# A change to a kernel

A Trainium2 kernel in raw Bass. Each change is traced through the code before it is run; then its result is given, and at the end why.

## The inputs

From the reference program:

~~~python
kernel_name = 'mk_seq_preln_d2_jaxref_r8_30d22e'
~~~

The reference program's inputs, by name, type and shape:

~~~text
L0_attn_x: float32 [8, 512, 128]
L0_attn_W_pe: float32 [8, 62]
L0_attn_b_pe: float32 [62]
L0_attn_stt_energy: float32 [1, 16, 1, 31]
L0_attn_W_fc: float32 [128, 128]
L0_attn_gamma: float32 [128]
L0_attn_beta: float32 [128]
L0_ffn_w_gate: float32 [352, 128]
L0_ffn_w_up: float32 [352, 128]
L0_ffn_w_down: float32 [128, 352]
L1_attn_qkv_w: float32 [128, 384]
L1_attn_qkv_b: float32 [384]
L1_attn_qn_scale: float32 [8]
L1_attn_qn_bias: float32 [8]
L1_attn_kn_scale: float32 [8]
L1_attn_kn_bias: float32 [8]
L1_attn_ttt_gate: float32 [128, 512]
L1_attn_ttt_val: float32 [128, 512]
L1_attn_ttt_proj: float32 [512, 128]
L1_attn_proj_w: float32 [128, 128]
L1_attn_proj_b: float32 [128]
L1_ffn_Wg: float32 [128, 8]
L1_ffn_bg: float32 [8]
L1_ffn_W1: float32 [8, 128, 512]
L1_ffn_b1: float32 [8, 512]
L1_ffn_W2: float32 [8, 512, 128]
L1_ffn_b2: float32 [8, 128]
~~~

## The kernel

This version passes the check below. Parts that the changes do not touch are left out, as marked.

~~~python
from contextlib import ExitStack
import numpy as np
import concourse.bass as bass
from concourse import mybir
F32 = mybir.dt.float32
I32 = mybir.dt.int32
BF16 = mybir.dt.bfloat16
U32 = mybir.dt.uint32
U16 = mybir.dt.uint16
ALU = mybir.AluOpType
ACT = mybir.ActivationFunctionType
AX = mybir.AxisListType
P = 128
# ... lines 14 to 16 left out
        self.sem, self.unit, self.credit = sem, unit, credit
    def at(self, count):
        return count * self.unit + self.credit * self.unit
    def again(self, total):
        return Signal(self.sem, self.unit, self.credit + total)
def build(nc, L0_attn_x, L0_attn_W_pe, L0_attn_b_pe, L0_attn_stt_energy, L0_attn_W_fc, L0_attn_gamma,
# ... lines 23 to 26 left out
    NB, L, D = L0_attn_x.shape
    T = NB * L
    NT = T // P
    TPB = L // P
# ... lines 31 to 33 left out
    HG = 4
# ... lines 35 to 39 left out
    with ExitStack() as ctx:
        def sb(name, *shape, dt=F32):
            return ctx.enter_context(nc.sbuf_tensor(name, list(shape), dt))
        def signal(name, unit=1, credit=0):
# ... lines 44 to 50 left out
        X = sb("X", P, NT, D)
# ... lines 52 to 77 left out
        def view(at, *shape, dt=None):
            n = int(np.prod(shape))
            v = arena[:, at:at + n]
            if dt is not None:
                v = v.bitcast(dt)
            if len(shape) == 1:
                return v
            names = "abcdef"[:len(shape)]
            return v.rearrange(f"p ({' '.join(names)}) -> p {' '.join(names)}",
                               **{n: s for n, s in zip(names[1:], shape[1:])})
# ... lines 88 to 104 left out
        BL = 32
        NBL = L // BL
        WIN = 2 * BL
        GW = NBL * WIN
        FIRST_TAP = BL - PAD
        assert KP == BL and HG * BL == P and HD * HG == BL and FIRST_TAP >= 0
# ... lines 111 to 138 left out
        assert o + 4 * 9 * P <= 30000, o + 4 * 9 * P
        TURN, DYN, GATE, FCB, ACC = 0, (1, 4), (2, 5), 3, (6, 7)
        WQB = (1, 2, 4)
        band_dram = nc.dram_tensor("band_scratch", (NB * NG * P * GW,), F32, kind="Internal").ap()
# ... lines 143 to 197 left out
        assert o4 + 6 * QN <= 30000
# ... lines 199 to 236 left out
        NE = L1_ffn_W1.shape[0]
        VN = view(2 * T // P * D, NT, D + NE)
        VN_END = 2 * T // P * D + NT * (D + NE)
        SQ = view(VN_END, NT, 2 * D)
        o5 = VN_END + 2 * T // P * D
# ... lines 242 to 259 left out
        assert o5 <= 30000, o5
# ... lines 261 to 270 left out
        k_dram = nc.dram_tensor("k_scratch", (NB, P, L), F32, kind="Internal").ap()
        kT_dram = nc.dram_tensor("kT_scratch", (NB, D, L), F32, kind="Internal").ap()
        qT_dram = nc.dram_tensor("qT_scratch", (NB, D, L), F32, kind="Internal").ap()
# ... lines 274 to 298 left out
        GRAD_SCALE = 2.0 / (T * D)
# ... lines 300 to 313 left out
        assert 4 * L + 12 * HID <= 2 * T // P * D
# ... lines 315 to 335 left out
        assert o7 <= 30000, o7
# ... lines 337 to 364 left out
        TOPK = 2
        ROUTE_PREFIX = 15
        CAP = -(-(12 * T * TOPK) // (10 * NE))
        FCH = FF // P
        CT = -(-CAP // P)
# ... lines 370 to 376 left out
        NEK = TOPK * NE
# ... lines 378 to 380 left out
        before = sb("before", P, P)
        REGION = NE * CAP
        ROWS = TOPK * REGION
        RW = D + 3
        FR, ZR = 19, 15
        fill = view(25500, FR, RW)
        zeros = view(25500 + FR * RW, ZR * RW)
        assert o7 <= 25500
        XR = view(17000, NT, RW)
        o9 = 17000 + NT * RW
        RS, CS, PS = 7, 12, 5
        GL = view(o9, TPB, NE)
        o9 += TPB * NE
        NA = TOPK * NT
# ... lines 395 to 398 left out
        gs = view(o9, 13, TPB)
        ge = view(o9 + 13 * TPB, 3, TPB, NE)
        o9 += 13 * TPB + 3 * TPB * NE
        gk = view(o9, 4, TPB, NEK)
        gr = view(o9 + 4 * TPB * NEK, NEK)
        gp = view(o9 + 4 * TPB * NEK + NEK, TPB, TOPK)
        o9 += 4 * TPB * NEK + NEK + TPB * TOPK
        ROW = view(o9, 12, NT)
        g_stats = view(o9 + 12 * NT, TPB, 6)
        o9 += 12 * NT + TPB * 6
        assert o9 <= 30000
        run = sb("run", P, NEK)
        second_at = sb("second_at", P, NE * CT)
        minus_half = sb("minus_half", P, TPB)
        powers = sb("powers", P, 3, TPB)
        gates_apart = signal("gates_apart")
        put_at = sb("put_at", P, NA, dt=U32)
        buf_dram = nc.dram_tensor("expert_in_scratch", (ROWS, RW), F32, kind="Internal").ap()
        rt = {"raw": xT5_mm.again(NB), "lx": xT5_ready.again(NB), "logits": res_ready.again(NB), "apart": logits_shifted,
              "gated": e_exp.again(NB * NG + NT), "step": fp4_step.again(9 + 4 * NB), "prefix_mm": wqT_mm.again(2),
# ... lines 419 to 429 stand in the diff
        filled = band_in[2].again(HG * NB)
        scattered = signal("scattered", 16)
        o10 = 0
        W1_l = view(o10, 2, FF)
        W2_l = view(o10 + 2 * FF, 2, FCH, D)
        o10 += 4 * FF
        bn_l = view(o10, 2, CT, RW)
        o10 += 2 * CT * RW
        b2_l = view(o10, 2, CT, RW)
        o10 += 2 * CT * RW
        y_at = view(o10, 2, CT, dt=U32)
        o10 += 2 * CT
        y_part, y_gate = view(o10, 2, CT), view(o10 + 2 * CT, 2, CT)
        o10 += 4 * CT
        bT = view(o10, CT * P)
        o10 += CT * P
        hE = view(o10, FCH, CT * P)
        o10 += FCH * CT * P
# ... lines 448 to 455 stand in the diff
        b1_s = sb("b1_s", P, 2, FCH)
# ... lines 457 to 462 stand in the diff
        ex = {"b1s": rt["lx"].again(3), "b1_mm": wfcT_mm.again(1), "b1": silu_ready.again(NT), "tr": hqT_mm.again(NT), "bT": hqT_ready.again(NT),
              "h_mm": qkv_mm.again(NT), "gelu": sig_ready.again(NB * NG), "y_mm": down_tile.again(NT), "y": v_biased.again(NT)}
        row_split = ex["tr"].again(3)
        w_load = [kT_saved[s].again(NB // 2) for s in range(2)]
        PIECES = [(4 * q, min(4 * q + 4, CT)) for q in range(3)]
        bn_load = [qT_saved[s].again(NB // 2) for s in range(2)]
        yo_put = [signal(f"yo_put{s}", 16) for s in range(3)]
        YO_BASE, ISSUED = (1, 1, 0), (TPB, TPB, CT - 2 * TPB)
        at_ready = qk_biased.again(NT)
        at_summed = sum_sq_ready.again(NB)
        merged = k_ready
        YO_FIRST = 1
        Y0_AFTER = (1, 0)
        y_scaled = scanned.again(NB)
        piece_in = [x_first.again(1), band_in[0].again(HG * NB), band_in[1].again(HG * NB)]
        piece_merged = diag_ready.again(NB)
        def by_tiles(engine, body):
            body(0, 0)
            body(1, 1)
            with engine.Fori(0, 3) as i:
                for c in range(2, 10):
                    body(8 * i + c, c)
            for n in range(26, NT):
                body(n, n)
        def layernorm_stats(src, n0, n1):
            for n in range(n0, n1):
                nc.vector.bn_stats(stats[:, n, :], src[:, n, :]).then_inc(ln["stats"].sem, ln["stats"].unit)
        CHAIN_OF = {0: 1, 1: 2}
        STEPS_BEFORE = {0: 0, 1: 11}
        lot_steps = [22]
        LOTS = [(0, 24), (0, 16), (24, 32), (16, 32), (0, 24), (24, 32)]
        GN_FIRST, LN_FIRST, GN_LAST, LN_LAST, LN3_FIRST, LN3_LAST = range(6)
        assert NT == 32 and NB == 8
        def layernorm_ve(dve, r, eps, n0=0, n1=NT):
            dve.wait_ge(ln["stats"].sem, ln["stats"].at(n1))
            base = STEPS_BEFORE[r]
            mean_e, m2_e, mean_o, m2_o = (stats[:, n0:n1, f] for f in (1, 2, 4, 5))
            t0, t1, t2, t3, mu, v_e = (t[:, n0:n1] for t in (rs0, rs1, rs2, rs3, mean, ve))
# ... lines 501 to 649 left out
        assert TPB == 4
# ... lines 651 to 717 left out
        XB = X[:].rearrange("p (b c) d -> p b (c d)", b=NB)
        XNB = XN[:].rearrange("p (b c) d -> p b (c d)", b=NB)
        @block.sync
        def _(sp):
            x_v = L0_attn_x.rearrange("b (p c) d -> p b (c d)", c=TPB)
            for (lo, hi), landed in zip(X_PARTS, (x_first, x_in[0], x_in[1])):
                sp.dma_start(XB[:, lo:hi, :], x_v[:, lo:hi, :]).then_inc(landed.sem, landed.unit)
# ... lines 725 to 754 left out
            def band_load(b, g):
# ... lines 756 to 758 left out
                for j in range(HG):
                    at = j * BL * GW
                    rows_ = band_rows(b, g)[at:at + BL * (GW - 1)].rearrange("(p x) -> p x", p=BL)
                    skewed = bass.AP(rows_.tensor, rows_.offset, [[GW - 1, BL], [1, GW]])
                    sp.dma_start(landed_w[j * BL:(j + 1) * BL, g, :], skewed).then_inc(band_in[g].sem, band_in[g].unit)
            for b in range(NB):
                for g in range(NG):
                    band_save(b, g)
                    if g:
                        band_load(b, g - 1)
                band_load(b, NG - 1)
            def save(dram, staged, ready, saved, g):
                sp.wait_ge(ready.sem, ready.at(g + 1))
                sp.dma_start(dram[g:g + 1].rearrange("g p t -> (g p) t"), staged[:, g % 2, :]).then_inc(saved[g % 2].sem, saved[g % 2].unit)
            def fill_rows():
                sp.wait_ge(fill_made.sem, fill_made.at(4))
                n_filled = 0
                for r0 in range(0, REGION // (P * ZR) * P * ZR, P * ZR):
                    sp.dma_start(buf_dram[r0:r0 + P * ZR, :].rearrange("(p r) w -> p (r w)", p=P), zeros[:, 0:ZR * RW]).then_inc(filled.sem, filled.unit)
                    n_filled += 1
                rest = REGION % (P * ZR)
                sp.dma_start(buf_dram[REGION - rest:REGION, :].rearrange("(p r) w -> p (r w)", r=2), zeros[0:rest // 2, 0:2 * RW]).then_inc(filled.sem, filled.unit)
                n_filled += 1
                for r0 in range(REGION, REGION + REGION // (P * FR) * P * FR, P * FR):
                    sp.dma_start(buf_dram[r0:r0 + P * FR, :].rearrange("(p r) w -> p (r w)", p=P), fill.rearrange("p r w -> p (r w)")).then_inc(filled.sem, filled.unit)
# ... lines 784 to 790 stand in the diff
                    sp.dma_start(kT_l[:, s, :], kT_dram[bass.ds(g, 1)].rearrange("g p t -> (g p) t")).then_inc(k_load[s].sem, k_load[s].unit)
                    sp.wait_ge(tt["gV"].sem, tt["gV"].at(r * NT + (g - 1) * TPB))
                    sp.dma_start(k_l[:, s].rearrange("p c d -> p (c d)"), k_dram[bass.ds(g, 1)].rearrange("g p t -> (g p) t")).then_inc(k_load[s].sem, k_load[s].unit)
                if r:
                    for g in range(NB):
                        load_k(g, g % 2)
                        if g == 1:
                            fill_rows()
                else:
                    def saved_k(g):
                        sp.wait_ge(kT_saved[g % 2].sem, kT_saved[g % 2].at(g // 2 + 1))
                        sp.wait_ge(k_saved[g % 2].sem, k_saved[g % 2].at(g // 2 + 1))
                        load_k(g, g % 2)
                    for g in range(NB + 1):
                        if g < NB:
                            save(kT_dram, kTs, kT_ready, kT_saved, g)
                            save(qT_dram, qTs, qT_ready, qT_saved, g)
                        if g:
                            save(k_dram, kBs, kB_ready, k_saved, g - 1)
                        if g == 4:
                            sp.wait_ge(kqT_mm.sem, kqT_mm.at(4))
                            saved_k(0)
                            saved_k(1)
                    for g in range(2, NB):
                        saved_k(g)
                    for s in range(2):
                        sp.wait_ge(qT_saved[s].sem, qT_saved[s].at(NB // 2))
            sp.wait_ge(tt["gV"].sem, tt["gV"].at(STEPS * NT))
            def load_q(g, s):
                sp.wait_ge(f_ab.sem, f_ab.at((g - 1) * HC))
# ... lines 821 to 827 stand in the diff
                load_q(g, g % 2)
            sp.wait_ge(f_hr.sem, f_hr.at(NB * HC))
            sp.wait_ge(f_o.sem, f_o.at(NB))
            def load_w(e, s):
                sp.wait_ge(ex["y_mm"].sem, ex["y_mm"].at((e - 1) * 3))
                sp.dma_start(W1_l[:, s:s + 1, :], L1_ffn_W1[bass.ds(e, 1)].rearrange("e d f -> d e f")).then_inc(w_load[s].sem, w_load[s].unit)
                sp.dma_start(W2_l[:, s], L1_ffn_W2[bass.ds(e, 1)].rearrange("e (c p) d -> p (e c) d", p=P)).then_inc(w_load[s].sem, w_load[s].unit)
            def load_rows(e, s):
                sp.wait_ge(at_ready.sem, at_ready.at(e - 1))
                sp.sem_inc(waited.sem, 1)
                sp.wait_ge(merged.sem, merged.at(e - 1))
                sp.sem_inc(waited.sem, 1)
                full = (CT - 1) * P
                for k, dst in ((0, bn_l), (1, b2_l)):
                    rows = buf_dram[bass.ds(e * CAP + k * REGION, CAP), :]
                    sp.dma_start(dst[:, s, 0:CT - 1, :], rows[0:full, :].rearrange("(c p) d -> p c d", p=P)).then_inc(bn_load[s].sem, bn_load[s].unit)
                    sp.dma_start(dst[0:CL, s, CT - 1, :], rows[full:CAP, :]).then_inc(bn_load[s].sem, bn_load[s].unit)
            def turn_rows(e):
                sp.wait_ge(row_split.sem, row_split.at(3 * e))
                sp.sem_inc(waited.sem, 1)
                for q, (c0, c1) in enumerate(PIECES):
                    sp.dma_start_transpose(rowT_halves[:, c0 * P:c1 * P].bitcast(U16).rearrange("p (b t) -> p b t", t=P),
                                           row_halves[:, c0 * P:c1 * P].bitcast(U16)).then_inc(row_turned[q].sem, row_turned[q].unit)
            load_w(0, 0)
            load_w(1, 1)
            sp.wait_ge(scattered.sem, scattered.at(NA))
            for q, (c0, c1) in enumerate(PIECES):
                for k, dst in ((0, bn_l), (1, b2_l)):
                    rows = buf_dram[k * REGION:k * REGION + CAP, :]
                    whole = min(c1, CT - 1)
                    sp.dma_start(dst[:, 0, c0:whole, :], rows[c0 * P:whole * P, :].rearrange("(c p) d -> p c d", p=P)).then_inc(piece_in[q].sem, piece_in[q].unit)
                    if c1 == CT:
                        sp.dma_start(dst[0:CL, 0, CT - 1, :], rows[(CT - 1) * P:CAP, :]).then_inc(piece_in[q].sem, piece_in[q].unit)
            load_rows(1, 1)
            turn_rows(1)
            with sp.Fori(0, NE // 2 - 1) as i:
                for s in range(2):
                    load_rows(2 * i + s + 2, s)
                    load_w(2 * i + s + 2, s)
                    turn_rows(2 * i + s + 2)
            BQ = NB // NQ
# ... lines 869 to 880 stand in the diff
        @block.gpsimd
        def _(pool):
            pool.iota(inv_count[:], [[1, L]], base=1, channel_multiplier=0, allow_small_or_imprecise_dtypes=True).then_inc(made.sem, made.unit)
            pool.memset(head_rows[:], 0.0).then_inc(zeroed.sem, zeroed.unit)
            pool.memset(ident[:], 0.0).then_inc(made.sem, made.unit)
            pool.memset(own_head[:], 1.0).then_inc(made.sem, made.unit)
            pool.memset(ones[:], 1.0).then_inc(made.sem, made.unit)
            for w in (w_dyn, w_gate):
                pool.memset(w[:].rearrange("p g (j k) -> p (g j) k", k=KP)[:, :, K:], 0.0)
            pool.wait_ge(made.sem, made.at(3))
            pool.affine_select(out=ident[:], in_=ident[:], compare_op=ALU.not_equal, fill=1.0, base=0,
                                        pattern=[[-1, P]], channel_multiplier=1).then_inc(made2.sem, made2.unit)
            pool.affine_select(out=own_head[:], in_=own_head[:], compare_op=ALU.is_ge, fill=0.0, base=0,
                                        pattern=[[-HD, H]], channel_multiplier=1).then_inc(made2.sem, made2.unit)
            pool.wait_ge(made2.sem, made2.at(2))
            pool.affine_select(out=own_head[:], in_=own_head[:], compare_op=ALU.is_ge, fill=0.0, base=HD - 1,
                                        pattern=[[HD, H]], channel_multiplier=-1).then_inc(made2.sem, made2.unit)
            for q in range(8):
                pool.memset(ci_diag.rearrange("p s g i j d -> p (s g i j d)")[:, q * L:(q + 1) * L], 0.0).then_inc(conv_zero.sem, conv_zero.unit)
            pool.memset(least_scale[:], -(2.0 ** 22) * 1e-12)
# ... lines 901 to 927 left out
            pool.iota(place_base[:, NE:], [[CAP, NE]], base=REGION + CAP - 1, channel_multiplier=0, allow_small_or_imprecise_dtypes=True).then_inc(rt_made.sem, rt_made.unit)
# ... lines 929 to 934 left out
            pool.dma_start(w_proj[:, 0:D], L1_attn_proj_w).then_inc(yo_put[0].sem, yo_put[0].unit)
            pool.dma_start(b_proj[:], L1_attn_proj_b.partition_broadcast(P)).then_inc(yo_put[1].sem, yo_put[1].unit)
# ... lines 937 to 1049 left out
            def between_tiles(r, n):
                if r == 0:
                    if n == 26:
                        pool.memset(fill[:, 0:10, :], 0.0).then_inc(fill_made.sem, fill_made.unit)
                    elif n == 27:
                        pool.memset(fill[:, 10:FR, :], 0.0).then_inc(fill_made.sem, fill_made.unit)
                    elif n == 28:
                        pool.wait_ge(fill_made.sem, fill_made.at(2))
                        pool.iota(fill[:, :, D], [[0, FR]], base=T, channel_multiplier=0, allow_small_or_imprecise_dtypes=True).then_inc(fill_made.sem, fill_made.unit)
# ... lines 1059 to 1064 left out
            for r in range(STEPS):
# ... lines 1066 to 1078 left out
                if r == 0:
                    pool.wait_ge(shift_ready.sem, shift_ready.at(3 + LN3_LAST))
                    pool.wait_ge(v_biased.sem, v_biased.at(NT))
                    pool.wait_ge(yo_put[1].sem, yo_put[1].at(YO_FIRST))
# ... lines 1083 to 1091 left out
            pool.iota(XR[:, :, D], [[L, NB], [1, TPB]], base=0, channel_multiplier=TPB, allow_small_or_imprecise_dtypes=True).then_inc(ns["ident"].sem, ns["ident"].unit)
            pool.wait_ge(ns["ident"].sem, ns["ident"].at(2))
            def scatter(a):
                pool.indirect_dma_start(
                    out=buf_dram, out_offset=bass.IndirectOffsetOnAxis(ap=put_at[:, a:a + 1], axis=0),
                    in_=XR[:, a // TOPK, :], in_offset=None, bounds_check=last_row, oob_is_err=False).then_inc(scattered.sem, scattered.unit)
            pool.wait_ge(filled.sem, filled.at(N_FILLED))
            GA = TPB * TOPK
            last_row = pool.to_reg(ROWS - 1)
            for g in range(1, NB + 2):
                if g <= NB:
                    pool.wait_ge(rt["ve"].sem, rt["ve"].at(g))
                    pool.tensor_tensor(out=powers[:, 2, :], in0=powers[:, 0, :], in1=powers[:, 1, :], op=ALU.pow).then_inc(rt["inv"].sem, rt["inv"].unit)
                if g >= 2:
                    pool.wait_ge(rt["gated"].sem, rt["gated"].at(g - 1))
                    pool.wait_ge(rt["xn"].sem, rt["xn"].at(g - 1))
                    pool.wait_ge(rt["put"].sem, rt["put"].at(g - 1))
                    for a in range((g - 2) * GA, (g - 1) * GA):
                        scatter(a)
            last_pair = pool.to_reg(TOPK * T - 1)
# ... lines 1112 to 1118 stand in the diff
                    pool.indirect_dma_start(
                        out=to, out_offset=bass.IndirectOffsetOnAxis(ap=y_at[0:r, s, j:j + 1], axis=0),
                        in_=yo[0:r, q, j % 4, :], in_offset=None, bounds_check=bound, oob_is_err=False).then_inc(yo_put[q].sem, yo_put[q].unit)
        @block.scalar
        def _(act):
            by_head = bass.AP(L0_attn_W_pe.tensor, L0_attn_W_pe.offset, [[0, H], [2 * K, HD], [1, 2 * K]])
            act.dma_start(w_pe[:], by_head).then_inc(first_in.sem, first_in.unit)
            act.dma_start(w_fc[:], L0_attn_W_fc).then_inc(wfc_in.sem, wfc_in.unit)
            layernorm_root(act, 0, 0, FIRST_TILES)
            act.wait_ge(shift_ready.sem, shift_ready.at(1))
            def normalised(b):
                if not 0 <= b < NB:
                    return
                if b == FIRST_TILES // TPB:
                    act.wait_ge(shift_ready.sem, shift_ready.at(2))
                for n in range(b * TPB, (b + 1) * TPB):
                    nc.scalar.activation(XN[:, n, :], X[:, n, :], ACT.Identity, bias=shift[:, n:n + 1], scale=rstd[:, n:n + 1]).then_inc(ln["out"].sem, ln["out"].unit)
            def gate(b, g):
                if not 0 <= b < NB:
                    return
# ... lines 1139 to 1165 left out
            def diagonal(b):
# ... lines 1167 to 1173 left out
                for j in range(HG):
                    rows_ = slice(j * BL, (j + 1) * BL)
                    ins = nc.scalar.activation(ci_diag[rows_, b % 2, :, :, j, :], ci_rows[rows_, :].rearrange("p (i g d) -> p g i d", i=NBL, g=NG), ACT.Copy)
# ... lines 1177 to 1260 left out
            def summed_down(g):
                act.wait_ge(down_tile.sem, down_tile.at((g + 1) * TPB))
                nc.scalar.activation(XB[:, g, :], bank[DOWN][:], ACT.Copy).then_inc(x2_ready.sem, x2_ready.unit)
# ... lines 1264 to 1438 left out
                    scaled_tokens(g - 1)
            def scaled_rows(e, s, q):
                act.wait_ge(ex["y"].sem, ex["y"].at(3 * e + q + 1))
                for j in range(4 * q, min(4 * q + 4, CT)):
                    r = P if j < CT - 1 else CL
                    nc.scalar.activation(yo[0:r, q, j % 4, :], yo[0:r, q, j % 4, :], ACT.Copy, scale=y_gate[0:r, s, j:j + 1]).then_inc(y_scaled.sem, y_scaled.unit)
            act.wait_ge(ex["b1"].sem, ex["b1"].at(1))
            def expert(e, s):
                act.wait_ge(ex["y_mm"].sem, ex["y_mm"].at(e * 3))
                act.wait_ge(ex["b1s"].sem, ex["b1s"].at(e + 1))
                for z, (q, c) in enumerate(ROW_ORDER):
                    at, w = QS[q]
                    act.wait_ge(ex["h_mm"].sem, ex["h_mm"].at(e * FCH * 3 + z + 1))
                    nc.scalar.activation(hE[:, c, at:at + w], bank[2 + z % 3][:, 0:w], ACT.Gelu_apprx_tanh,
                                         bias=b1_s[:, s, c:c + 1]).then_inc(ex["gelu"].sem, ex["gelu"].unit)
                    if (q, c) == Y0_AFTER:
                        scaled_rows(e, s, 0)
                for q in (1, 2):
                    scaled_rows(e, s, q)
            for e in range(NE):
# ... lines 1459 to 1465 stand in the diff
            pe.wait_ge(made2.sem, made2.at(1))
            pe.wait_ge(made.sem, made.at(4))
            def turn(b):
                if not 0 <= b < NB:
                    return
                pe.wait_ge(ln["out"].sem, ln["out"].at((b + 1) * TPB))
                if b:
                    pe.wait_ge(scanned.sem, scanned.at(b))
                for j in range(TPB):
                    m = nc.tensor.transpose(bank[TURN][:].rearrange("d (p j) -> d j p", j=TPB)[:, j, :], XN[:, b * TPB + j, :], ident[:])
                m.then_inc(turned.sem, turned.unit)
            def energy_parts(b, g):
                if not 0 <= b < NB:
                    return
                n = NG * b + g
                pe.wait_ge(averaged.sem, averaged.at(b + 1))
                if n >= 2:
                    pe.wait_ge(sig_ready.sem, sig_ready.at(n - 1))
                    pe.wait_ge(dyn_ready.sem, dyn_ready.at(n - 1))
                nc.tensor.matmul(bank[DYN[g % 2]][:], w_dyn[:, g, :], ciT[:, b % 2, :], start=True, stop=True)
                nc.tensor.matmul(bank[GATE[g % 2]][:], w_gate[:, g, :], ciT[:, b % 2, :], start=True, stop=True).then_inc(gates.sem, gates.unit)
            def convolve(b, g):
# ... lines 1488 to 1494 left out
                rows_ = slice(g * BL, (g + 1) * BL)
                for z, i in enumerate([*range(0, NBL, 2), *range(1, NBL, 2)]):
                    t0, t1 = i * BL, min((i + 2) * BL, L)
                    m = nc.tensor.matmul(bank[ACC[b % 2]][rows_, t0:t1], ci_diag[:, b % 2, g, i].rearrange("p j d -> p (j d)"),
# ... lines 1499 to 1620 left out
            def turn_kq(g):
                pe.wait_ge(unit_ready.sem, unit_ready.at(g + 1))
                for part, (at_, to, done) in enumerate(((D, 6, kT_ready), (0, 7, qT_ready))):
                    if g:
                        pe.wait_ge(done.sem, done.at(g))
                    for j in range(TPB):
                        m = nc.tensor.transpose(bank[to][:, j * P:(j + 1) * P], QK[:, g * TPB + j, at_:at_ + D], ident[:])
# ... lines 1628 to 1654 left out
            for r in range(STEPS):
# ... lines 1656 to 1772 left out
                if r == 0:
                    for i in range(2):
                        pe.wait_ge(yo_put[i].sem, yo_put[i].at(YO_FIRST))
# ... lines 1776 to 1802 left out
            def projection_weights():
                pe.wait_ge(ns["upd"].sem, ns["upd"].at(3 * STEPS))
                pe.wait_ge(yo_put[0].sem, yo_put[0].at(YO_FIRST))
# ... lines 1806 to 1863 left out
            def expert(e, i, s, last=False):
                pe.wait_ge(w_load[s].sem, w_load[s].at(2 * (i + 1)))
                for z, (q, c) in enumerate(ROW_ORDER):
                    at, w = QS[q]
                    if c == 0:
                        pe.wait_ge(ex["bT"].sem, ex["bT"].at(3 * e + q + 1))
                    pe.wait_ge(ex["gelu"].sem, ex["gelu"].at(e * FCH * 3 + z + 1 - 3))
                    mm(bank[2 + z % 3][:, 0:w], W1_l[:, s, c * P:(c + 1) * P], bT[:, at:at + w]).then_inc(ex["h_mm"].sem, ex["h_mm"].unit)
                    if (q, c) == Y0_AFTER:
                        pe.wait_ge(ex["gelu"].sem, ex["gelu"].at(e * FCH * 3 + FCH))
                        out_rows(e, s, 0)
                    if (q, c) == (2, 0) and last:
                        pe.wait_ge(ex["gelu"].sem, ex["gelu"].at(e * FCH * 3 + 2 * FCH))
                        out_rows(e, s, 1)
                for q in (2,) if last else (1, 2):
                    pe.wait_ge(ex["gelu"].sem, ex["gelu"].at(e * FCH * 3 + (q + 1) * FCH))
                    out_rows(e, s, q)
# ... lines 1881 to 1888 left out
            with pe.Fori(0, NE // 2 - 1) as i:
                for s in range(2):
                    expert(2 * i + s, i, s)
            expert(NE - 2, NE // 2 - 1, 0)
            expert(NE - 1, NE // 2 - 1, 1, last=True)
            pe.wait_ge(ex["bT"].sem, ex["bT"].at(3 * NE))
        @block.vector
        def _(dve):
# ... lines 1897 to 2000 left out
            def first_sum(b):
                dve.wait_ge(xbeta_ready.sem, xbeta_ready.at(b + 1))
                dve.wait_ge(gamma_applied.sem, gamma_applied.at(b + 1))
                nc.vector.tensor_tensor(XB[:, b, :], XNB[:, b, :], XB[:, b, :], ALU.add).then_inc(x1_ready.sem, x1_ready.unit)
# ... lines 2005 to 2234 left out
            def moments(g):
                base = RS * g
                dve.wait_ge(f_o.sem, f_o.at(g + 1))
                tiles = slice(g * TPB, (g + 1) * TPB)
                TT(X[:, tiles, :], quarter[:, :, 0:D], X[:, tiles, :], ALU.add).then_inc(x3_ready.sem, x3_ready.unit)
                if g == 0:
                    dve.wait_ge(rt["lx"].sem, rt["lx"].at(3))
                TT(GL, quarter[:, :, D:D + NE], router_x[:, tiles, :], ALU.add).then_inc(rt["raw"].sem, rt["raw"].unit)
# ... lines 2243 to 2273 left out
            def choices(g):
                tiles, cs, base = slice(g * TPB, (g + 1) * TPB), rt["choice"], CS * g
                lg, best, pr2 = LG[:, tiles, :], ROW[:, 0, tiles], ge[:, 2]
# ... lines 2277 to 2291 left out
                TT(OHK[:, tiles, 0:NE], ge[:, 1], wide(gs[:, 10, :], TPB), ALU.is_equal).then_inc(cs.sem, cs.unit)
                dve.wait_ge(cs.sem, cs.at(base + 6))
                v.scalar_tensor_tensor(out=pr2, in0=OHK[:, tiles, 0:NE], scalar=-1e30, in1=lg, op0=ALU.mult, op1=ALU.add).then_inc(cs.sem, cs.unit)
# ... lines 2295 to 2306 left out
                TT(OHK[:, tiles, NE:], ge[:, 1], wide(gs[:, 11, :], TPB), ALU.is_equal).then_inc(cs.sem, cs.unit)
                dve.wait_ge(cs.sem, cs.at(base + 12))
                v.tensor_reduce(gr, OHK[:, tiles, :].rearrange("p c e -> p e c"), AX.X, ALU.add).then_inc(rt["index"].sem, rt["index"].unit)
            def gates_of(g):
                tiles = slice(g * TPB, (g + 1) * TPB)
                dve.wait_ge(gates_apart.sem, gates_apart.at(g + 1))
                v.tensor_scalar(XR[:, tiles, D + 1], XR[:, tiles, D + 2], -0.5, 0.5, ALU.mult, ALU.add).then_inc(rt["gated"].sem, rt["gated"].unit)
# ... lines 2314 to 2321 left out
            def places(g):
                tiles, ps, base = slice(g * TPB, (g + 1) * TPB), rt["place"], PS * g
                oh = OHK[:, tiles, :]
# ... lines 2325 to 2334 left out
                v.tensor_copy(put_at[:, g * TPB * TOPK:(g + 1) * TPB * TOPK], gp.rearrange("p c k -> p (c k)")).then_inc(rt["put"].sem, rt["put"].unit)
# ... lines 2336 to 2344 left out
                        if c == 1 and g >= 2:
                            positions_read(g - 2)
                            places(g - 2)
                            gates_of(g - 2)
                        if c == 3 and g:
                            normalise_tokens(g - 1)
                        dve.wait_ge(f_sr.sem, f_sr.at(z + 1))
                        if c == 0:
                            dve.wait_ge(f_o.sem, f_o.at(g + 1 - 2))
                        TT(f_h[:, s, c, :], f_s[:, z % FRING, :], bank[2 * (z % FRING) + 1][:], ALU.mult).then_inc(f_hr.sem, f_hr.unit)
                else:
                    positions_read(g - 2)
                    places(g - 2)
                    gates_of(g - 2)
                    if g == NB:
                        normalise_tokens(g - 1)
                if 1 <= g <= NB:
                    choices(g - 1)
            step = rs.again(RS * NB)
            dve.wait_ge(rt["counted"].sem, rt["counted"].at(1))
# ... lines 2365 to 2370 stand in the diff
                    r = P if j < CT - 1 else CL
                    ins = v.scalar_tensor_tensor(out=bn_l[0:r, s, j, :], in0=b2_l[0:r, s, j, :], scalar=second_at[0:r, bass.ds(e * CT + j, 1)],
                                                 in1=bn_l[0:r, s, j, :], op0=ALU.mult, op1=ALU.add)
                ins.then_inc(merged.sem, merged.unit)
                dve.wait_ge(merged.sem, merged.at(e + 1))
            def halves(x, c0, c1):
                return x[:, c0 * P:c1 * P].bitcast(U16).rearrange("p (u k) -> p u k", u=2)
            def split_rows(s, q):
                c0, c1 = PIECES[q]
                v.tensor_copy(halves(row_halves, c0, c1).rearrange("p u (c d) -> p u c d", d=D),
                              bn_l[:, s, c0:c1, 0:D].bitcast(U16).rearrange("p c (d u) -> p u c d", u=2)).then_inc(row_split.sem, row_split.unit)
            def rows_ready(e, q):
                c0, c1 = PIECES[q]
                dve.wait_ge(row_turned[q].sem, row_turned[q].at(e))
                dve.wait_ge(ex["h_mm"].sem, ex["h_mm"].at((e - 1) * FCH * 3 + (q + 1) * FCH))
                v.tensor_copy(bT[:, c0 * P:c1 * P].bitcast(U16).rearrange("p (k u) -> p u k", u=2),
                              halves(rowT_halves, c0, c1)).then_inc(ex["bT"].sem, ex["bT"].unit)
            def bias_ready(e, s):
                v.tensor_copy(b1_s[:, s, :], b1_T[:, bass.ds(e * FCH, FCH)]).then_inc(ex["b1s"].sem, ex["b1s"].unit)
            def biased(e, s, q):
                dve.wait_ge(ex["y_mm"].sem, ex["y_mm"].at(3 * e + q + 1))
                dve.wait_ge(yo_put[q].sem, yo_put[q].at(YO_BASE[q] + ISSUED[q] * e))
                if q < 2:
                    TT(yo[:, q], bank[5 + q][:].rearrange("p (c d) -> p c d", d=D),
                                  b2_b[:, bass.ds(e, 1), :].to_broadcast([P, TPB, D]), ALU.add).then_inc(ex["y"].sem, ex["y"].unit)
# ... lines 2396 to 2406 stand in the diff
                    v.scalar_tensor_tensor(out=y_at[:, s, full], in0=second_at[:, bass.ds(e * CT, CT - 1)], scalar=float(T),
                                           in1=bn_l[:, s, full, D], op0=ALU.mult, op1=ALU.add)
                    v.scalar_tensor_tensor(out=y_at[0:CL, s, rest], in0=second_at[0:CL, bass.ds(e * CT + CT - 1, 1)], scalar=float(T),
                                           in1=bn_l[0:CL, s, rest, D], op0=ALU.mult, op1=ALU.add)
                dve.wait_ge(at_summed.sem, at_summed.at(e + 1))
                TT(y_gate[:, s, full], y_part[:, s, full], bn_l[:, s, full, D + 1], ALU.add)
                TT(y_gate[0:CL, s, rest], y_part[0:CL, s, rest], bn_l[0:CL, s, rest, D + 1], ALU.add).then_inc(at_ready.sem, at_ready.unit)
                dve.wait_ge(at_ready.sem, at_ready.at(e + 1))
                biased(e, s, 0)
                if not last:
# ... lines 2417 to 2427 stand in the diff
                        split_rows(s, q)
            dve.wait_ge(ex["b1"].sem, ex["b1"].at(1))
            def merge_piece(q):
                c0, c1 = PIECES[q]
                dve.wait_ge(piece_in[q].sem, piece_in[q].at(4 if c1 == CT else 2))
                for j in range(c0, c1):
                    r = P if j < CT - 1 else CL
                    ins = v.scalar_tensor_tensor(out=bn_l[0:r, 0, j, :], in0=b2_l[0:r, 0, j, :], scalar=second_at[0:r, j:j + 1],
                                                 in1=bn_l[0:r, 0, j, :], op0=ALU.mult, op1=ALU.add)
                ins.then_inc(piece_merged.sem, piece_merged.unit)
            def piece_ready(q):
                w = (PIECES[q][1] - PIECES[q][0]) * P if q < 2 else P + CL
                dve.wait_ge(ex["tr"].sem, ex["tr"].at(q + 1))
                v.tensor_copy(bT[:, q * 512:q * 512 + w], bank[q % 2][:, 0:w]).then_inc(ex["bT"].sem, ex["bT"].unit)
            merge_piece(0)
            merge_piece(1)
            v.tensor_copy(b1_s[:, 0, :], b1_T[:, 0:FCH]).then_inc(ex["b1s"].sem, ex["b1s"].unit)
            piece_ready(0)
            merge_piece(2)
            piece_ready(1)
            piece_ready(2)
            dve.wait_ge(piece_merged.sem, piece_merged.at(3))
            v.memset(y_part[:, 0, :], 0.0).then_inc(merged.sem, merged.unit)
            dve.wait_ge(merged.sem, merged.at(1))
            merge(1, 1, 4)
            for q in range(3):
                split_rows(1, q)
# ... lines 2455 to 2472 stand in the diff
        'L1_attn_qn_scale', 'L1_attn_qn_bias', 'L1_attn_kn_scale', 'L1_attn_kn_bias', 'L1_attn_ttt_gate',
        'L1_attn_ttt_val', 'L1_attn_ttt_proj', 'L1_attn_proj_w', 'L1_attn_proj_b', 'L1_ffn_Wg', 'L1_ffn_bg',
        'L1_ffn_W1', 'L1_ffn_b1', 'L1_ffn_W2', 'L1_ffn_b2']
_OUTS = [((8, 512, 128), 'float32')]
def kernel(**inputs):
    import numpy as _np
    import concourse.bacc as _bacc
    from concourse import mybir as _mybir
    from concourse.bass_utils import run_bass_kernel_spmd as _run
    nc = _bacc.Bacc("TRN2", target_bir_lowering=False, num_devices=1)
    arrays, args = {}, []
    for name in _INS:
        a = _np.ascontiguousarray(inputs[name])
        arrays[f"in_{name}_dram"] = a
        args.append(nc.dram_tensor(f"in_{name}_dram", a.shape, _mybir.dt.from_np(a.dtype), kind="ExternalInput").ap())
    for i, (shape, dtype) in enumerate(_OUTS):
        dt = _mybir.dt.from_np(_np.dtype(dtype))
        args.append(nc.dram_tensor(f"out_{i}_dram", shape, dt, kind="ExternalOutput").ap())
    build(nc, *args)
    r = _run(nc, [arrays], core_ids=[0])
    got = tuple(r.results[0][f"out_{i}_dram"] for i in range(len(_OUTS)))
    return got[0]
~~~

## The check

Each version is built for the chip and then run in the instruction-level simulator with its race detector on. The run must end, and the outputs must be finite and agree with the reference within bounds. A version can fail by a data race, a semaphore race, a deadlock, NaN or inf, wrong values, a read of memory that it has not written, or a refusal by the build. The simulator fills memory that was never written with NaN and refuses most reads of bytes that still belong to an earlier tile.

## Change 1, to the kernel above

~~~diff
--- before.py
+++ after.py
@@ -419,11 +419,13 @@
               "choice": x_level.again(2 * NB), "place": nrm_step.again(7 * NB), "scale": unit_ready.again(NB),
               "index": wq_ready.again(5), "ve": ln["ve"].again(8), "inv": ln["std"].again(8),
               "xn": ln["out"].again(3 * NT), "put": q_scaled, "counted": q_ready}
-        N_FILLED = 6 + REGION // (P * FR) + 1 + 3
+        N_FILLED = 6 + REGION // (P * FR) + 1 + 4
         pair_dram = nc.dram_tensor("pair_rows_scratch", (TOPK * T, D), F32, kind="Internal").ap()
         last_dram = nc.dram_tensor("last_rows_scratch", (T, D), F32, kind="Internal").ap()
+        seventh_dram = nc.dram_tensor("seventh_rows_scratch", (T, D), F32, kind="Internal").ap()
         pair_rows = view(17000, TOPK, NB, TPB * D)
-        last_rows = view(17000 + TOPK * NB * TPB * D, NB, TPB * D)
+        last_rows = pair_rows[:, 0]
+        seventh_rows = view(17000 + TOPK * NB * TPB * D, NB, TPB * D)
         assert 17000 + (TOPK + 1) * NB * TPB * D <= 30000
         fill_made = signal("fill_made")
         rt_made = signal("rt_made")
@@ -448,8 +450,9 @@
         yo = view(o10, 3, TPB, D)
         o10 += 3 * TPB * D
         assert o10 <= 17000, o10
-        row_halves = view(22000, CT * P)
-        rowT_halves = view(22000 + CT * P, CT * P)
+        row_halves = view(o10, CT * P)
+        assert o10 + CT * P <= 17000
+        rowT_halves = view(17000 + TOPK * NB * TPB * D, CT * P)
         row_turned = [k_load[0].again(NB * STEPS), k_load[1].again(NB * STEPS), q_load[0].again(NB // 2)]
         b1_n = sb("b1_n", NE * FCH, P)
         b1_T = sb("b1_T", P, NE * FCH)
@@ -457,6 +460,8 @@
         b2_b = sb("b2_b", P, NE, D)
         NQ = 4
         pair_in = [band_saved[q].again(NB) for q in range(NQ)]
+        seventh_in = [pair_in[q].again(TOPK) for q in range(NQ)]
+        N_SUMS = TOPK * NQ + NQ
         last_in = [x_in[0].again(1), x_in[1].again(1), band_in[3].again(HG * NB), first_in.again(N_FIRST),
                    *(row_turned[q].again(NE - 1) for q in range(3)), q_load[1].again(NB // 2)]
         x_summed = x1_ready.again(NB)
@@ -784,7 +789,7 @@
                     n_filled += 1
                 rest = REGION % (P * FR)
                 sp.dma_start(buf_dram[ROWS - rest:, :], fill[0:rest, 0, :]).then_inc(filled.sem, filled.unit)
-                assert rest <= P and n_filled + 1 + 3 == N_FILLED
+                assert rest <= P and n_filled + 1 + 4 == N_FILLED
             for r in range(STEPS):
                 def load_k(g, s):
                     sp.wait_ge(tt["b"].sem, tt["b"].at(r * NT + (g - 1) * TPB))
@@ -821,7 +826,7 @@
                 sp.dma_start(qT_l[:, s, :], qT_dram[bass.ds(g, 1)].rearrange("g p t -> (g p) t")).then_inc(q_load[s].sem, q_load[s].unit)
             load_q(0, 0)
             load_q(1, 1)
-            for rows_ in (pair_dram[0:T], pair_dram[T:2 * T], last_dram):
+            for rows_ in (pair_dram[0:T], pair_dram[T:2 * T], seventh_dram, last_dram):
                 sp.dma_start(rows_.rearrange("(p r) d -> p (r d)", p=P).rearrange("p (a k) -> p a k", k=1024),
                              zeros[:, 0:1024].unsqueeze(1).to_broadcast([P, T // P * D // 1024, 1024])).then_inc(filled.sem, filled.unit)
             for g in range(2, NB):
@@ -869,12 +874,18 @@
             pair_v = pair_dram.rearrange("(k b p c) d -> k p b (c d)", k=TOPK, b=NB, c=TPB)
             last_v = last_dram.rearrange("(b p c) d -> p b (c d)", b=NB, c=TPB)
             for q in range(3):
-                sp.wait_ge(yo_put[q].sem, yo_put[q].at(YO_BASE[q] + ISSUED[q] * (NE - 1)))
+                sp.wait_ge(yo_put[q].sem, yo_put[q].at(YO_BASE[q] + ISSUED[q] * (NE - 2)))
             for q in range(NQ):
                 for k in range(TOPK):
                     sp.dma_start(pair_rows[:, k, q * BQ:(q + 1) * BQ, :], pair_v[k, :, q * BQ:(q + 1) * BQ, :]).then_inc(pair_in[q].sem, pair_in[q].unit)
+            seventh_v = seventh_dram.rearrange("(b p c) d -> p b (c d)", b=NB, c=TPB)
+            for q in range(3):
+                sp.wait_ge(yo_put[q].sem, yo_put[q].at(YO_BASE[q] + ISSUED[q] * (NE - 1)))
+            for q in range(NQ):
+                sp.dma_start(seventh_rows[:, q * BQ:(q + 1) * BQ, :], seventh_v[:, q * BQ:(q + 1) * BQ, :]).then_inc(seventh_in[q].sem, seventh_in[q].unit)
             for q in range(3):
                 sp.wait_ge(yo_put[q].sem, yo_put[q].at(YO_BASE[q] + ISSUED[q] * NE))
+            sp.wait_ge(x_summed.sem, x_summed.at(TOPK * NQ))
             for b in range(NB):
                 sp.dma_start(last_rows[:, b, :], last_v[:, b, :]).then_inc(last_in[b].sem, last_in[b].unit)
             sp.wait_ge(stored.sem, stored.at(NB))
@@ -1112,7 +1123,10 @@
             last_token = pool.to_reg(T - 1)
             for e in range(NE):
                 s = e % 2
-                to, bound = (pair_dram, last_pair) if e < NE - 1 else (last_dram, last_token)
+                if e < NE - 2:
+                    to, bound = pair_dram, last_pair
+                else:
+                    to, bound = seventh_dram if e == NE - 2 else last_dram, last_token
                 for j in range(CT):
                     q, r = j // 4, P if j < CT - 1 else CL
                     pool.wait_ge(y_scaled.sem, y_scaled.at(CT * e + j + 1))
@@ -1459,7 +1473,7 @@
                 expert(e, e % 2)
             o_v = out.rearrange("b (p c) d -> p b (c d)", c=TPB)
             for b in range(NB):
-                act.wait_ge(x_summed.sem, x_summed.at(TOPK * NQ + b + 1))
+                act.wait_ge(x_summed.sem, x_summed.at(N_SUMS + b + 1))
                 act.dma_start(o_v[:, b, :], XB[:, b, :]).then_inc(stored.sem, stored.unit)
         @block.tensor
         def _(pe):
@@ -2365,6 +2379,13 @@
             over = second_at[:].rearrange("p (e c) -> p e c", c=CT)
             TT(over, slot_at[:].unsqueeze(1).to_broadcast([P, NE, CT]), bank[7][:, 0:NE].unsqueeze(2).to_broadcast([P, NE, CT]), ALU.is_ge).then_inc(step.sem, step.unit)
             dve.wait_ge(step.sem, step.at(1))
+            BQ = NB // NQ
+            def pairs_added(q):
+                tiles = slice(q * BQ, (q + 1) * BQ)
+                dve.wait_ge(pair_in[q].sem, pair_in[q].at(TOPK))
+                TT(XB[:, tiles, :], XB[:, tiles, :], pair_rows[:, 0, tiles, :], ALU.add).then_inc(x_summed.sem, x_summed.unit)
+                dve.wait_ge(x_summed.sem, x_summed.at(TOPK * q + 1))
+                TT(XB[:, tiles, :], XB[:, tiles, :], pair_rows[:, 1, tiles, :], ALU.add).then_inc(x_summed.sem, x_summed.unit)
             def merge(e, s, loads):
                 dve.wait_ge(bn_load[s].sem, bn_load[s].at(loads))
                 for j in range(CT):
@@ -2396,11 +2417,11 @@
                 else:
                     TT(yo[:, q, 0:1, :], bank[5 + q][:, 0:D].unsqueeze(1), b2_b[:, bass.ds(e, 1), :], ALU.add)
                     TT(yo[0:CL, q, 1:2, :], bank[5 + q][0:CL, D:2 * D].unsqueeze(1), b2_b[0:CL, bass.ds(e, 1), :], ALU.add).then_inc(ex["y"].sem, ex["y"].unit)
-            def expert(e, i, s, further=True, last=False):
+            def expert(e, i, s, further=True, own=False, last=False):
                 full, rest = slice(0, CT - 1), slice(CT - 1, CT)
                 TT(y_part[:, s, full], bn_l[:, s, full, D + 2], second_at[:, bass.ds(e * CT, CT - 1)], ALU.mult)
                 TT(y_part[0:CL, s, rest], bn_l[0:CL, s, rest, D + 2], second_at[0:CL, bass.ds(e * CT + CT - 1, 1)], ALU.mult).then_inc(at_summed.sem, at_summed.unit)
-                if last:
+                if own:
                     v.tensor_copy(y_at[:, s, full], bn_l[:, s, full, D])
                     v.tensor_copy(y_at[0:CL, s, rest], bn_l[0:CL, s, rest, D])
                 else:
@@ -2417,11 +2438,16 @@
                     rows_ready(e + 1, 0)
                     rows_ready(e + 1, 1)
                     bias_ready(e + 1, 1 - s)
+                if last:
+                    pairs_added(0)
+                    pairs_added(1)
                 if further:
                     merge(e + 2, s, 4 * (i + 1 + s))
                 biased(e, s, 1)
                 if not last:
                     rows_ready(e + 1, 2)
+                else:
+                    pairs_added(2)
                 biased(e, s, 2)
                 if further:
                     for q in range(3):
@@ -2455,18 +2481,17 @@
             with dve.Fori(0, NE // 2 - 1) as i:
                 for s in range(2):
                     expert(2 * i + s, i, s)
-            expert(NE - 2, NE // 2 - 1, 0, further=False)
-            expert(NE - 1, NE // 2 - 1, 1, further=False, last=True)
-            BQ = NB // NQ
+            expert(NE - 2, NE // 2 - 1, 0, further=False, own=True)
+            expert(NE - 1, NE // 2 - 1, 1, further=False, own=True, last=True)
+            pairs_added(3)
             for q in range(NQ):
                 tiles = slice(q * BQ, (q + 1) * BQ)
-                dve.wait_ge(pair_in[q].sem, pair_in[q].at(TOPK))
-                TT(XB[:, tiles, :], XB[:, tiles, :], pair_rows[:, 0, tiles, :], ALU.add).then_inc(x_summed.sem, x_summed.unit)
-                dve.wait_ge(x_summed.sem, x_summed.at(TOPK * q + 1))
-                TT(XB[:, tiles, :], XB[:, tiles, :], pair_rows[:, 1, tiles, :], ALU.add).then_inc(x_summed.sem, x_summed.unit)
+                dve.wait_ge(seventh_in[q].sem, seventh_in[q].at(1))
+                dve.wait_ge(x_summed.sem, x_summed.at(TOPK * NQ))
+                TT(XB[:, tiles, :], XB[:, tiles, :], seventh_rows[:, tiles, :], ALU.add).then_inc(x_summed.sem, x_summed.unit)
             for b in range(NB):
                 dve.wait_ge(last_in[b].sem, last_in[b].at(1))
-                dve.wait_ge(x_summed.sem, x_summed.at(TOPK * NQ))
+                dve.wait_ge(x_summed.sem, x_summed.at(N_SUMS))
                 TT(XB[:, b, :], XB[:, b, :], last_rows[:, b, :], ALU.add).then_inc(x_summed.sem, x_summed.unit)
 _INS = ['L0_attn_x', 'L0_attn_W_pe', 'L0_attn_b_pe', 'L0_attn_stt_energy', 'L0_attn_W_fc', 'L0_attn_gamma',
         'L0_attn_beta', 'L0_ffn_w_gate', 'L0_ffn_w_up', 'L0_ffn_w_down', 'L1_attn_qkv_w', 'L1_attn_qkv_b',
~~~

### Trace

1. The diff, hunk by hunk.
- `N_FILLED` goes up by one. `seventh_dram` is new, `last_rows` becomes `pair_rows[:, 0]`, and `seventh_rows` takes the old `last_rows` place.
- `row_halves` moves to `o10`, and `rowT_halves` to 25192.
- `seventh_in[q] = pair_in[q].again(TOPK)` is new, and `N_SUMS = TOPK * NQ + NQ`.
- The fill assert follows, and the zeroing DMA loop gains `seventh_dram`.
- Sync: the pair loads wait for `NE - 2` experts and the seventh loads for `NE - 1`. The last loads also wait for `x_summed`.
- Pool: expert `NE - 2` scatters into `seventh_dram` with `last_token`.
- Scalar: the store waits use `N_SUMS`.
- Vector: `pairs_added` is new, `own` splits off from `last`, pair sums move into expert 7, and seventh sums come before the last sums.

2. Sizes. `NB=8`, `L=512`, `D=128` give T=4096, NT=32, TPB=4. "seventh" fits NE=8, so CAP=1229, CT=10, CL=77, RW=131. FF=512 is taken from the layout, since doubling it would break the old `o10 <= 17000`. NQ=4, BQ=2.

3. Does `row_halves` fit? In words: weights 2048, `bn_l` 2620 and `b2_l` 2620 give 7288. `y_at` brings 7308, the two gate views 7348, `bT` 8628, `hE` (4*1280) 13748 and `yo` (1536) 15284. Adding 1280 gives 16564, within 17000 by 436 words (1744 bytes). `seventh_rows` is 25192..29288, under 30000.

4. Is the transpose still legal? `rowT_halves`, the destination, starts at 25192*4 = 100768 bytes, a multiple of 32. `row_halves`, the source, starts at 15284*4 = 61136, which is 16 past a multiple of 32; the old 88000 was aligned. The Trainium skill's page "DMA: Bandwidth & Descriptors" lists SBUF alignment of 32 bytes for a DMA transpose without saying which side. The arena base is also unseen. This stays a risk on the build side, not a derived refusal.

5. Who else uses the moved buffers' bytes? `rowT_halves` 25192..26472 overlaps `fill` (from 25500). The fill DMAs are closed by `pool.wait_ge(filled.sem, filled.at(N_FILLED))` before any scatter, and sync waits for `scattered` before the first transpose. Some older tenants of 15284..16564 are in left-out lines. The first split, `split_rows(1, q)`, follows loads that waited for every scatter.

6. Filled count: one added DMA, one added to the constant. Sync issues it before the waits that Pool depends on. `zeros[:, 0:1024]` is 27989..29013, read before `filled` is complete, and `seventh_rows` overwrites it only at the end. This count agrees.

7. Early pair load. Could expert 5's scatter be incomplete at `YO_BASE[q] + ISSUED[q] * (NE - 2)`? For q=0 that is 1+4*6 = 25. Expert 6's piece 0 is scattered only after `biased(6, 0, 0)`, which itself waits for 25. The same holds for q=1 (25) and q=2 (0+2*6=12), so expert 6's increments cannot fill in for expert 5's. Pool no longer writes `pair_dram` for e=6, so reading it then is ordered. The destination 17000..25192 holds XR, read by finished scatters; both half buffers have left it.

8. Seventh load over `rowT_halves`. The last reader is `rows_ready(7, 2)`, in Vector's `expert(6)` before `biased(6, 0, 2)`. Sync waits for all three `yo_put` counts at seven experts (29, 29, 14), and the q=2 count comes after that `biased`, on an engine whose queue is strict FIFO. Row order is therefore safe.

9. Expert 6 indices. `own=True` copies column D, the token number, into `y_at`, with filler T beyond bound T-1. Each token goes to one expert at most once, so rows are unique. Expert 7 keeps the same form.

10. `last_rows` aliases `pair_rows[:, 0]`. The read side is closed by `sp.wait_ge(x_summed.sem, x_summed.at(TOPK * NQ))`, that is 8, reached at the second add of `pairs_added(3)`. That add needs only `pair_in`, issued earlier on sync, so no cycle forms.

11. Sum counts. Pair adds give 1..8, seventh adds 9..12, last adds 13..20. `N_SUMS`=12; the store for b waits for 13+b. Each q adds to its own tiles, and the wait for 8 precedes the seventh adds. For last adds the wait is 12. These counts hold.

12. Semaphores of the loads. `pair_in[q]` is `band_saved[q].again(8)`. With a unit of 16 and base B, the two pair loads raise it to B+32. `seventh_in[q]` is the same semaphore, going to B+48. Vector waits for B+32 in `pairs_added(q)`. Can the seventh load's increments be present before that wait is met?

13. Trace for q=0. Sync issues eight pair loads after the counts 25, 25, 12, then waits only for `yo_put` at 29, 29, 14. No sync wait names `pair_in` or `x_summed` before the seventh loads. The `yo_put` counts come from expert 6: Vector `biased(6, ...)`, Scalar scaling, Pool scatter. None of these waits for a pair load. The first Vector wait on `pair_in[0]` is in `expert(7)`, after `biased(7, 1, 0)`, which itself waits for `yo_put[0]` 29. So the seventh load can be issued with both pair loads unfinished and before Vector's wait is met.

14. Does issuing all three from sync order them? The skill's DMA page says completion is not FIFO per issuing engine, and that two DMAs in flight sharing a semaphore can let a wait pass early. B+32 can be made of part of the pair increments and part of the seventh's. Vector could then read `pair_rows` before they land. For q=3 it is the same: `pairs_added(3)` is after expert 7, with the seventh loads likelier still to have been issued.

15. Is this different from the waits nearby? `load_rows` waits for `merged` and `at_ready` of the previous expert before raising `bn_load` again, and `load_w` waits for `y_mm`. The eight last loads have `last_in` on other semaphores. Of these loads, only the seventh loads raise a semaphore with a pending wait on a smaller value. In time, expert 6 separates the two loads by much work, so values would likely be right. The ordering is still only timing.

16. Weighing. Counts, capacities, aliases and indices close. What remains is the shared `band_saved[q]` semaphore, where a wait for B+32 faces 48 unordered increments on every schedule, and the 16-byte source offset of the transpose, whose rule is unclear. The first is derived from printed lines, so the forecast is that the race detector reports a semaphore race at the `pair_in` wait; a pass remains possible if it treats one queue's DMAs as completing in order.

Verdict before the run: it fails with a semaphore race (chance of passing: 36 in 100).

### Result

The version failed with a semaphore race.

~~~text
SemaphoreRace: DVE (I-11479) waits for semaphore $135 band_saved0 >= 160, which can be met by SP (I-644) (incremented it to 144), SP (I-645) (incremented it to 160) and also by SP (I-645) (incremented it to 160), SP (I-655) (incremented it to 176): on hardware the wait may pass after either.
~~~

## Trying a fix

Steps 12 to 14 found it: Vector's wait for `band_saved0 >= 160` is `pair_in[0].at(TOPK)`. SP's I-644 and I-645 are the pair loads, and I-655, reaching 176, is the seventh load. Sync must see both pair loads land before raising each `band_saved[q]` again.

~~~diff
--- before.py
+++ after.py
@@ -883,4 +883,5 @@
                 sp.wait_ge(yo_put[q].sem, yo_put[q].at(YO_BASE[q] + ISSUED[q] * (NE - 1)))
             for q in range(NQ):
+                sp.wait_ge(pair_in[q].sem, pair_in[q].at(TOPK))
                 sp.dma_start(seventh_rows[:, q * BQ:(q + 1) * BQ, :], seventh_v[:, q * BQ:(q + 1) * BQ, :]).then_inc(seventh_in[q].sem, seventh_in[q].unit)
             for q in range(3):
~~~

Each seventh increment now follows both increments that Vector's wait counts, so 160 can only mean that the pair loads landed. All four semaphores get the wait. No cycle forms, since the pair loads are issued earlier on sync. Counts and space stay the same. The remaining risk is a hidden fault: the moved `row_halves` over older tenants in left-out lines, or its 16-byte source offset. A pass is likely. Chance of passing: 85 in 100.

The patched version passed the check.

The run confirms that the added wait removes the semaphore race and that no second fault stops the check; the patched version was not run on a chip. The patch cures the fault. It gives up the overlap of each seventh load with the pair loads of its own `q`, and sync also holds back later seventh loads. Separate, already consumed semaphores for `seventh_in` would also do.

## Why change 1 failed

The Trainium skill's DMA page gives the rule: completion is not FIFO per issuing engine, and two in-flight DMAs on one semaphore can pass a wait early. Before the change the same pair wait stood, but nothing later raised `band_saved`. A chip could be harmed: `pair_rows` may be read before it lands (not run).

The trace in hindsight. The forecast was right; steps 12 to 14 decided it. Step 15 is false where it says `load_rows` waits for `merged` and `at_ready` "of the previous expert". `merged.at(e - 1)` and `at_ready.at(e - 1)` cover experts up to e-2, the slot's previous user; the conclusion stands, since `bn_load[s]` was last raised for e-2. Step 10 says too much where it says that the second add of `pairs_added(3)` "needs only `pair_in`": that add also waits for `x_summed` at 7 and stands behind Vector's `expert(7)`, with its own waits. None of these needs a last load, so no cycle forms. FF=512 in step 2 is inferred, and step 5 rests partly on left-out tenants of the arena. The transpose source doubt of step 4 stays in the patched version, since `row_halves` is not moved back, so build and simulator accept it there; the arena base is unseen and a chip is not settled.

To carry over. When a change lets further DMAs raise a semaphore on which a smaller wait stands, as `again` does here, check that they cannot start before either the increments that the wait counts have arrived or the wait has been met; one queue does not order the completions.
